# A change to a kernel

A Trainium2 kernel in raw Bass. Each change is traced through the code before it is run; then its result is given, and at the end why.

## The inputs

The reference program's inputs, by name, type and shape:

~~~text
x: float32 [8, 256, 128]
cond_8: float32 [8, 8]
L0_cond_weight: float32 [8, 128, 128]
L0_cond_mask: float32 [128, 128]
L0_cond_bias: float32 [128]
L0_ffn_gate_w: float32 [128, 8]
L0_ffn_Wg: float32 [8, 128, 352]
L0_ffn_Wu: float32 [8, 128, 352]
L0_ffn_Wd: float32 [8, 352, 128]
L0_ffn_Sg: float32 [128, 176]
L0_ffn_Su: float32 [128, 176]
L0_ffn_Sd: float32 [176, 128]
L1_cond_skill_gate: float32 [8, 128, 512]
L1_cond_skill_up: float32 [8, 128, 512]
L1_cond_skill_down: float32 [8, 512, 128]
L1_cond_shared_gate: float32 [128, 512]
L1_cond_shared_up: float32 [128, 512]
L1_cond_shared_down: float32 [512, 128]
L1_ffn_in_proj_w: float32 [384, 128]
L1_ffn_in_proj_b: float32 [384]
L1_ffn_out_proj_w: float32 [128, 128]
L1_ffn_out_proj_b: float32 [128]
L1_ffn_ln1_g: float32 [128]
L1_ffn_ln1_b: float32 [128]
L1_ffn_ln2_g: float32 [128]
L1_ffn_ln2_b: float32 [128]
L1_ffn_wg: float32 [128, 8]
L1_ffn_w1: float32 [8, 128, 512]
L1_ffn_b1: float32 [8, 512]
L1_ffn_w2: float32 [8, 512, 128]
L1_ffn_b2: float32 [8, 128]
~~~

## The kernel

This version passes the check below. Parts that the changes do not touch are left out, as marked.

~~~python
from contextlib import ExitStack
import concourse.bass as bass
from concourse import mybir
import numpy as np
ALU = mybir.AluOpType
ACT = mybir.ActivationFunctionType
AX = mybir.AxisListType
F32 = mybir.dt.float32
F32R = mybir.dt.float32r
F16 = mybir.dt.float16
BF16 = mybir.dt.bfloat16
I32 = mybir.dt.int32
U32 = mybir.dt.uint32
P = 128
B, N, D = 8, 256, 128
T = B * N
NT = T // P
E = 8
# ... lines 19 to 21 left out
F1 = 512
C1 = F1 // P
# ... lines 24 to 29 stand in the diff
BIG = 3.0e38
EPS = 1e-5
SKILL_SCALE = 1.0 / 12.0
BLK = 4
NB = NT // BLK
CONST = {}
_at = 0
for _name, _width in (("ident", P), ("iota", P), ("before", P), ("row_before", P), ("row_same", P),
# ... lines 38 to 42 left out
def shape_constants():
    k = np.arange(P)[:, None]
    m = np.arange(P)[None, :]
    c = np.zeros((P, CONST_W), np.float32)
    def put(name, a):
        c[:, CONST[name][0]:CONST[name][1]] = a
    put("ident", k == m)
    put("iota", m + 0 * k)
    put("before", k < m)
# ... lines 52 to 58 stand in the diff
    put("ones", 1.0)
    put("eye8", np.eye(E).reshape(1, -1) + 0 * k)
    put("own_group", k // E == np.arange(G)[None, :])
    put("repeat8", (k < E) & (m % E == k))
    return c
def block_kernel(nc, xT_d, x_d, cond_d, cw_d, cmask_d, cbias_d, vecs_d, const_d, gate_d, wgu_d, wd_d,
                 sgu_d, sd_d, wexp_d, wsh_d, w1_d, w2_d, b1_d, b2_d, wqkv_d, wo_d, bqkv_d, wg_d, cols1_d, out_d):
    with ExitStack() as ctx:
        def sb(name, shape, dt=F32):
            return ctx.enter_context(nc.sbuf_tensor(name, shape, dt))
        def sem(name):
            return ctx.enter_context(nc.semaphore(name))
        bank = [ctx.enter_context(nc.psum_tensor(f"bank{i}", [P, 512], F32)) for i in range(8)]
# ... lines 72 to 75 left out
        xT = sb("xT", [P, T])
        y_bc = sb("y_bc", [P, B * E])
# ... lines 78 to 85 stand in the diff
        sd = sb("sd", [SC, 2, D])
        wk = [sb(f"wk{k}", [P, 3 * F1]) for k in range(2)]
# ... lines 88 to 91 left out
        wqkv = sb("wqkv", [P, 3 * D])
        wo = sb("wo", [P, D])
        bqkv = sb("bqkv", [P, 3])
        wg = sb("wg", [P, E])
# ... lines 96 to 99 left out
        h0r = sb("h0r", [P, NT, D])
# ... lines 101 to 151 left out
        cols1 = sb("cols1", [P, 2])
        half1 = sb("half1", [P, 2, D])
        x1t = sb("x1t", [P, 2, 2, D])
# ... lines 155 to 160 stand in the diff
        c_ge = sb("c_ge", [P, D])
# ... lines 162 to 179 stand in the diff
        nrm = batches(prod_flat[:, 0:1024])
        part = prod_flat.rearrange("p (a e d) -> p a e d", a=4, e=E // 2)
# ... lines 182 to 184 left out
        rs1 = sb("rs1", [P, 2, BLK])
# ... lines 186 to 188 left out
        shift1 = sb("shift1", [P, 2, BLK])
        y1T = cw[:, :, :, :].rearrange("p a e d -> p (a e) d")
        lg1 = lg
# ... lines 192 to 199 left out
        sm1 = sb("sm1", [P, 6, G])
        gkT = sb("gkT", [P, P])
# ... lines 202 to 208 stand in the diff
                tiles_ctx.enter_context(nc.sbuf_tensor(name, shape, dt)) for name, shape, dt in (
                    ("wgu", [P, E * 2 * F0], F32), ("wd", [P, E, 3, D], F32), ("sgl", [SC, 2, 512], F32),
                    ("ohhi", [P, 2 * NT, SLOT_TILES], F16), ("xg", [P, 4, D], F32), ("hid", [P, 2, 3 * P], F32),
                    ("ysb", [P, 4, D], F32)))
        with ExitStack() as gemma_ctx:
# ... lines 214 to 217 left out
            x1T_hi, x1T_lo = (gemma_ctx.enter_context(nc.sbuf_tensor(f"x1T_{part}", [P, 2, N], F32R))
                              for part in ("hi", "lo"))
            hb_hi, hb_lo = (gemma_ctx.enter_context(nc.sbuf_tensor(f"hb_{part}", [P, 2, 512], F32R))
# ... lines 221 to 226 stand in the diff
        s_dve = sem("dve_chain")
        s_wb, s_h0p, s_r0p, s_h0, s_h0r, s_h0st, s_lgp = (
            sem(n) for n in ("cond_weights", "h0T_product", "h0_rows_product", "h0T_ready",
                             "h0_rows_ready", "h0_rows_stored", "logits_product"))
        s_ssu, s_sde = sem("shared_up_copied"), sem("shared_down_copied")
        s_pool = sem("pool_chain")
        s_castb, s_taken, s_pre, s_dlt, s_edl, s_onehot, s_tab, s_slots, s_pos = (
            sem(n) for n in ("constants_cast", "taken_ready", "prefix_product", "gap_ready",
                             "gap_exp", "onehots_ready", "slot_table_product", "slots_ready",
                             "positions_ready"))
        s_cd, s_ce, s_cr = sem("cond_gap_ready"), sem("cond_exp"), sem("cond_router_ready")
        s_w12p, s_w12, s_cp, s_c8, s_c2p, s_cge = (
            sem(n) for n in ("w12_product", "w12_ready", "c_product", "c_ready",
                             "c_repeat_product", "c_repeat_ready"))
        s_sgp, s_ssl, s_sact, s_sdp, s_xs = (
            sem(n) for n in ("shared_gu", "shared_silu", "shared_act", "shared_down", "xs_ready"))
        s_hpad = sem("hid_padding")
        s_xg = [sem(f"xg_in{i}") for i in range(4)]
        s_X, s_xe, s_G, s_sl, s_hm, s_H, s_he, s_D, s_ye = (
            sem(n) for n in ("xg_turned", "xgT_ready", "gu_product", "silu_ready", "hid_ready",
                             "hid_turned", "hidT_ready", "down_product", "y_ready"))
        s_yst = [sem(f"y_stored{i}") for i in range(4)]
        s_yg = [sem(f"yg_in{i}") for i in range(2)]
        s_half, s_x1, s_x1st, s_x1p, s_x1T = (
            sem(n) for n in ("x1_half", "x1_ready", "x1_stored", "x1_turned", "x1T_ready"))
        s_x1h = sem("x1_half_rows")
        s_wk = [sem(f"skill_gate_up_in{k}") for k in range(2)]
        s_wd = [sem(f"skill_down_in{k}") for k in range(2)]
        s_whi = [sem(f"gate_up_hi{k}") for k in range(3)]
        s_wlo = [sem(f"gate_up_lo{k}") for k in range(2)]
        s_dhi = [sem(f"down_hi{k}") for k in range(3)]
        s_dlo = [sem(f"down_lo{k}") for k in range(2)]
        s_lo0, s_hhi, s_hlo = sem("first_lo"), sem("gemma_hid_hi"), sem("gemma_hid_lo")
# ... lines 260 to 273 stand in the diff
                             "norm2_scaled", "last_final_ready"))
        s_l1, s_gap1, s_e1, s_oh1, s_loc, s_gk, s_gkp, s_gkT, s_bp, s_base = (
            sem(n) for n in ("moe_logits", "moe_gap", "moe_exp", "moe_onehot", "moe_location",
                             "moe_gates", "gates_turned", "gatesT_ready", "bias_product",
                             "base_ready"))
        s_x1g, s_cblk, s_ym, s_fo, s_lgc, s_part, s_psum = (
            sem(n) for n in ("x1_grouped_in", "cblk_ready", "moe_product", "final_ready",
                             "moe_logits_copied", "moe_parts_ready", "moe_parts_summed"))
        s_fsta = sem("out_stored_by_scalar")
        s_fst = [sem(f"out_stored{i}") for i in range(2)]
        group = lambda ap, g: ap[:, P * g:P * g + P]
        block = ctx.enter_context(nc.Block())
        def store_out(engine, batches_of_groups, members, stored):
            for q in batches_of_groups:
                if q < NB - 1:
                    engine.wait_ge(s_fo, q + 1)
                for j in members:
# ... lines 291 to 293 left out
                    engine.dma_start(out_d[:, GN * g:GN * g + GN, :], fin[:, q % 2, j, :]).then_inc(stored[q % 2], 16)
# ... lines 295 to 371 left out
        def _(pool):
            nc.gpsimd.memset(hid[:], 0.0).then_inc(s_hpad, 1)
            pool.wait_ge(s_const, 16)
            nc.gpsimd.tensor_copy(before_b[:], K("before")).then_inc(s_castb, 1)
            nc.gpsimd.tensor_copy(ones_b[:], K("ones")).then_inc(s_castb, 1)
            nc.gpsimd.tensor_copy(ident_b[:], K("ident")).then_inc(s_castb, 1)
            nc.gpsimd.tensor_copy(mask_b[:], K("mask").unsqueeze(1).broadcast_to([P, H, P])).then_inc(s_castb, 1)
# ... lines 379 to 415 left out
            def split_lo(b, k, which, hi, lo, hi_ready, lo_ready):
                pool.wait_ge(hi_ready[k], b + 1)
                nc.gpsimd.tensor_tensor(lo[k][:], wk[k][:, which], hi[k][:].bitcast(F32), ALU.subtract).then_inc(lo_ready[k], 1)
# ... lines 419 to 422 left out
            for b in range(1, B):
                split_lo(b, 1, slice(0, 2 * F1), w_hi, w_lo, s_whi, s_wlo)
                for k in range(2):
                    split_lo(b, k, slice(2 * F1, 3 * F1), d_hi, d_lo, s_dhi, s_dlo)
                if b + 2 < B:
                    gather_results(b + 2)
                for g in range((b - 1) * G // (B - 1), b * G // (B - 1)):
# ... lines 430 to 435 stand in the diff
            def link(ins):
                chain[0] += 1
                ins.then_inc(s_pool, 1)
                pool.wait_ge(s_pool, chain[0])
            def newton_steps(q):
                w, z, v = rs1[:, q % 2], newton[:, q % 2], var_e[:, q % 2]
# ... lines 442 to 446 left out
            def rows(vec):
                return vec.unsqueeze(1).broadcast_to([P, BLK, D])
            def scale_and_shift(q):
# ... lines 450 to 455 stand in the diff
                if q == 0:
                    pool.wait_ge(s_x1g, 16 * B)
                    nc.gpsimd.tensor_tensor(x1g[:], x1g[:], n2_bc.unsqueeze(1).broadcast_to([P, G, D]), ALU.add).then_inc(s_xb, 1)
# ... lines 459 to 477 left out
        def _(act):
            act.wait_ge(s_cond, 80)
            for blk in range(NB):
                act.wait_ge(s_h0p, blk + 1)
                nc.scalar.activation(h0T[:, 512 * blk:512 * blk + 512], bank[blk % 2][:], ACT.Identity,
                                     bias=cbias[:]).then_inc(s_h0, 1)
# ... lines 484 to 530 left out
            def x1T_copy(b, par):
                act.wait_ge(s_x1p, b + 1)
                nc.scalar.activation(x1T_hi[:, par], bank[6 + par][:, 0:N], ACT.Copy).then_inc(s_x1T, 1)
            def split_hi(b, k, raw, first=False):
# ... lines 535 to 537 left out
                nc.scalar.activation(w_hi[k][:], raw[:, 0:2 * F1], ACT.Copy).then_inc(s_whi[k], 1)
            def gelu(b, hh, ring):
# ... lines 540 to 542 left out
                nc.scalar.activation(gl[:, hh % 2], bank[hh % 2][:], ACT.Gelu_apprx_tanh).then_inc(s_gl, 1)
            def z_copy(b):
# ... lines 545 to 550 stand in the diff
                    act.wait_ge(s_dn, b * 6 - 6 + 2 * (k + 1))
                nc.scalar.activation(d_hi[k][:], raw[:, 2 * F1:], ACT.Copy).then_inc(s_dhi[k], 1)
            def hid_hi(b, hh, ring):
                act.wait_ge(s_m1, b * 6 + (hh + 1))
                if ring:
                    act.wait_ge(s_dn, b * 6 + (hh - 1))
                nc.scalar.activation(hb_hi[:, hh % 2], hb[:, hh % 2], ACT.Copy).then_inc(s_hhi, 1)
            def act_row(b, par, first=False, last=False):
                for hh in range(6):
                    if hh == 2 and not first:
                        z_copy(b - 1)
                    if hh > 0:
                        hid_hi(b, hh - 1, not (first and hh <= 2))
                    elif not first:
                        hid_hi(b - 1, 5, True)
                    gelu(b, hh, not (first and hh < 2))
                    if hh < 2 and not first:
# ... lines 568 to 573 stand in the diff
                        split_hi(b + 1, 1, wk[1])
            act.wait_ge(s_D, SLOT_TILES)
            for k, raw in enumerate((*wk, wsh)):
                split_hi(0, k, raw, first=True)
                split_down_hi(0, k, raw, first=True)
            nc.scalar.activation(warm[:], cbias[:], ACT.Gelu_apprx_tanh)
            act.wait_ge(s_w12p, 1)
            for i in range(2):
                nc.scalar.activation(W12[:, 512 * i:512 * i + 512], bank[2 + i][:], ACT.Copy).then_inc(s_w12, 1)
            x1T_copy(0, 0)
            act.wait_ge(s_c2p, 1)
            nc.scalar.activation(c_ge[:], bank[5][:, 0:P], ACT.Copy).then_inc(s_cge, 1)
            act_row(0, 0, first=True)
            act_row(1, 1)
            with act.Fori(1, B // 2 - 1) as bp:
                for u in range(2):
                    act_row(bp * 2 + u, u)
# ... lines 591 to 640 stand in the diff
            nc.scalar.activation(gkT[:], bank[3][:, 0:P], ACT.Copy).then_inc(s_gkT, 1)
            def normalise2(q):
# ... lines 643 to 645 left out
                for j in range(BLK):
                    nc.scalar.activation(nrm2[:, q % 2, j], macc[:, q % 2, j], ACT.Identity,
                                         bias=shift1[:, q % 2, j:j + 1], scale=rs1[:, q % 2, j:j + 1]).then_inc(s_nr2, 1)
            def base_copy(blk):
                act.wait_ge(s_bp, blk + 1)
                nc.scalar.activation(base[:, BLK * blk:BLK * blk + BLK],
                                     bank[4 + blk][:].rearrange("p (g d) -> p g d", g=BLK), ACT.Copy).then_inc(s_base, 1)
            base_copy(0)
            act.wait_ge(s_gk, 1)
            for g in range(G):
# ... lines 656 to 658 left out
                for e in range(E // 2):
                    nc.scalar.activation(part[:, g % 4, e], bank[2 * (g % 4) + 1][:, D * e:D * e + D], ACT.Copy,
                                         scale=gk[:, g, E // 2 + e:E // 2 + e + 1]).then_inc(s_part, 1)
# ... lines 662 to 671 left out
        def _(pe):
            ident = K("ident")
            mm = nc.tensor.matmul
# ... lines 675 to 680 left out
            def keep_warm(count, target, source):
                for _ in range(count):
                    mm(target[:], source[:, 0:P], source[:, 0:BLK * P], start=True, stop=True)
            mask_flat = mask_b[:].rearrange("p h k -> p (h k)")
# ... lines 685 to 855 left out
            def gemma_down(b, hh, first):
# ... lines 857 to 862 left out
                for c in range(2):
# ... lines 864 to 866 left out
                    mm(o, d_hi[k][:, a:a + P], hb_hi[:, hh % 2, n], start=(hh == 0 and c == 0), stop=False,
                       skip_group_check=True)
# ... lines 869 to 871 left out
                last.then_inc(s_dn, 1)
# ... lines 873 to 884 left out
            mm(bank[5][:, 0:D], K("repeat8")[0:E], c_e[:], start=True, stop=True).then_inc(s_c2p, 1)
            pe.wait_ge(s_w12, 2)
            pe_row(0, 0, first=True)
# ... lines 888 to 891 left out
            pe_row(B - 2, 0)
            pe_row(B - 1, 1, last=True)
# ... lines 894 to 991 stand in the diff
                   skip_group_check=True)
            pe.wait_ge(s_oh1, 1)
            flat = lambda t: t[:].rearrange("p g e -> p (g e)")
            mm(bank[2][:, 0:P], rowm["row_before"][:], flat(tsum_b), start=True, stop=False)
            mm(bank[2][:, 0:P], rowm["row_same"][:], flat(exb), start=False, stop=False)
            mm(bank[2][:, 0:P], rowm["row_same_before"][:], flat(oh1b), start=False, stop=True).then_inc(s_loc, 1)
            keep_warm(3, bank[3], mask_flat)
            pe.wait_ge(s_gk, 1)
            pe.transpose(bank[3][:, 0:P], flat(gk), ident).then_inc(s_gkp, 1)
            pe.wait_ge(s_gkT, 1)
            pe.wait_ge(s_cblk, 1)
            for blk in range(NB):
                for j in range(BLK):
                    last = mm(bank[4 + blk][:, P * j:P * j + P], gkT[:], cblk[:, BLK * blk + j], start=False, stop=True,
                              skip_group_check=True)
# ... lines 1007 to 1017 left out
        def _(dve):
            v = nc.vector
            chain = [0]
            def link(ins):
                chain[0] += 1
                ins.then_inc(s_dve, 1)
                dve.wait_ge(s_dve, chain[0])
            def row(ap, n):
                return ap.unsqueeze(1).broadcast_to([P, n, ap.shape[-1]])
            def col(ap, n=E):
                return ap.unsqueeze(2).broadcast_to([P, ap.shape[-1], n])
# ... lines 1029 to 1035 left out
            def row_stats(src, q):
                for j in range(BLK):
                    chain[0] += 1
                    v.bn_stats(st1[:, q % 2, j], src[:, q % 2, j]).then_inc(s_dve, 1)
                return chain[0]
            def row_moments(q, stats):
                dve.wait_ge(s_dve, stats)
                for j in range(BLK):
                    ins = v.bn_aggr(mv1[:, q % 2, j], st1[:, q % 2, j])
                link(ins)
                chain[0] += 1
                v.tensor_scalar(var_e[:, q % 2], mv1[:, q % 2, :, 1], EPS, None, ALU.add).then_inc(s_dve, 1)
                return chain[0]
            def first_guess(q, variances):
                dve.wait_ge(s_dve, variances)
                w = rs1[:, q % 2]
                link(v.tensor_scalar(w.bitcast(I32), var_e[:, q % 2].bitcast(I32), 1, None, ALU.logical_shift_right))
                return v.tensor_scalar(w.bitcast(I32), w.bitcast(I32), -1.0, float(0x5f3759df), ALU.mult, ALU.add)
            def moments(src, q):
                return first_guess(q, row_moments(q, row_stats(src, q)))
            def last_normalise(src, out, q):
                w, z, h = rs1[:, q % 2], newton[:, q % 2], half_var[:, q % 2]
                link(v.tensor_scalar(h, var_e[:, q % 2], -0.5, None, ALU.mult))
                for _ in range(3):
                    link(v.tensor_tensor(z, w, w, ALU.mult))
                    link(v.tensor_tensor(z, z, h, ALU.mult))
                    link(v.scalar_tensor_tensor(out=w, in0=z, scalar=1.5, in1=w, op0=ALU.add, op1=ALU.mult))
                for j in range(BLK):
                    ins = v.tensor_scalar(out[:, q % 2, j], src[:, q % 2, j], mv1[:, q % 2, j, 0:1],
                                          rs1[:, q % 2, j:j + 1], ALU.subtract, ALU.mult)
                return ins
# ... lines 1067 to 1289 left out
            for k, raw in enumerate((*wk, wsh)):
                split_lo(0, k, raw, s_lo0)
                dve.wait_ge(s_dhi[k], 1)
                v.tensor_tensor(d_lo[k][:], raw[:, 2 * F1:], d_hi[k][:].bitcast(F32), ALU.subtract).then_inc(s_lo0, 1)
# ... lines 1294 to 1298 left out
            dve_row(0, 0, 64, None, first=True)
# ... lines 1300 to 1303 left out
            dve_row(B - 2, 0, 64 * (B // 2), B - 2)
            dve_row(B - 1, 1, None, None, last=True)
# ... lines 1306 to 1371 stand in the diff
            dve.wait_ge(s_e1, 1)
            first_max(e1[:], G, sm1[:, 1], sm1[:, 2], oh1[:], Q[:])
# ... lines 1374 to 1380 left out
            dve.sem_inc(s_oh1, 1)
# ... lines 1382 to 1389 left out
            v.tensor_tensor(gk[:], oh1[:], col(sm1[:, 4]), ALU.mult).then_inc(s_gk, 1)
# ... lines 1391 to 1422 left out
            for j in range(BLK):
                v.tensor_tensor(nrg2[:, q % 2, j], nrm2[:, q % 2, j], g2_bc, ALU.mult).then_inc(s_dve, 1)
# ... lines 1425 to 1428 left out
def kernel(**a):
# ... lines 1430 to 1439 left out
    def gemma(gate, up, down):
        d = np.moveaxis(down.reshape(-1, C1, P, D), 2, 1).reshape(-1, P, C1 * D)
        return np.concatenate([gate.reshape(-1, D, F1), up.reshape(-1, D, F1), d], axis=2)
    c = {k[3:]: v for k, v in a.items() if k.startswith("L1_")}
    ins = {
        "xT": x.T,
        "x_rows": x,
        "cond": a["cond_8"],
# ... lines 1448 to 1454 stand in the diff
        "wgu": np.moveaxis(np.concatenate([a["L0_ffn_Wg"], a["L0_ffn_Wu"]], axis=2), 1, 0).reshape(D, E * 2 * F0),
        "wd": wd,
        "sgu": np.concatenate([a["L0_ffn_Sg"], a["L0_ffn_Su"]], axis=1),
# ... lines 1458 to 1480 left out
~~~

## The check

Each version is built for the chip and then run in the instruction-level simulator with its race detector on. The run must end, and the outputs must be finite and agree with the reference within bounds. A version can fail by a data race, a semaphore race, a deadlock, NaN or inf, wrong values, a read of memory that it has not written, or a refusal by the build. The simulator fills memory that was never written with NaN and refuses most reads of bytes that still belong to an earlier tile. The race detector takes semaphore waits and drains, with what follows from them, as order. Queue order serves between TensorE's matmuls and transposes, except in the row-tile case below; on another engine it does not order a compute instruction's write after an earlier compute instruction's read, whatever the distance. It also counts as data races, when nothing orders them, two engines on one PSUM bank and 32-partition quadrant, reads included; two matmuls from different row tiles of one tiling mode into one bank and quadrant; and two Pool instructions in which different Q7 cores both read or both write the same 16 partitions, the cores being counted from each operand's start partition. A wait on an engine's compute instruction covers its earlier compute instructions. Most reads of SBUF or PSUM bytes last written under another tensor's name are refused, padding included.

## Change 1, to the kernel above

~~~diff
--- before.py
+++ after.py
@@ -24,6 +24,7 @@
 C2 = 512 // P
 H, HD = 4, 32
 G, GN = 16, 16
+SUB, SN = 4, 4
 CAP = T // E
 SLOT_TILES = 2 * T // P + E - 1
 ROUNDS = -(-SLOT_TILES // 4)
@@ -52,7 +53,7 @@
     put("row_before", k // GN < m // GN)
     put("row_same", k // GN == m // GN)
     put("row_same_before", (k // GN == m // GN) & (k < m))
-    put("mask", np.where((k - m) % GN == 0, 0.0, -1.0e30))
+    put("mask", np.where((k - m) % SN == 0, 0.0, -1.0e30))
     put("token", k + P * np.arange(NT)[None, :])
     put("tile_start", P * np.arange(SLOT_TILES)[None, :] + 0 * k)
     put("restart", (np.arange(E * G)[None, :] % G != 0) + 0 * k)
@@ -78,8 +79,8 @@
         cw = sb("cw", [P, 2, E, P])
         cmask = sb("cmask", [P, P])
         cbias = sb("cbias", [P, 1])
-        vecs = sb("vecs", [P, 5, P])
-        cbias_bc, bv_bc, bo_bc, g2_bc, n2_bc = (vecs[:, i, :] for i in range(5))
+        vecs = sb("vecs", [P, 4, P])
+        cbias_bc, bo_bc, g2_bc, n2_bc = (vecs[:, i, :] for i in range(4))
         const = sb("const", [P, CONST_W])
         gate_w = sb("gate_w", [P, E])
         sgu = sb("sgu", [P, 2 * FS])
@@ -155,6 +156,7 @@
         gl = acts[:, 0:2]
         hb = acts[:, 2:4]
         zT = xT
+        zS = h0r[:].rearrange("p t d -> p (t d)")
         W12 = wbt[:].rearrange("p b d -> p (b d)")
         b1w2 = acts[:, 0:2].rearrange("p a (e d) -> p (a e) d", e=E // 2)
         c_e = sb("c_e", [E, D])
@@ -162,18 +164,16 @@
         qT = h0T
         bq_s = sb("bq_s", [P, 1])
         kz = w12in[:, :, :, :, :].rearrange("p a e c d -> p (a e c d)").rearrange(
-            "p (g h k) -> p g h k", g=G, h=H)
+            "p (g s h k) -> p g s h k", g=G, s=SUB, h=H)
         mask_b = sb("mask_b", [P, H, P], BF16)
         ident_b = sb("ident_b", [P, P], BF16)
-        nmax = sb("nmax", [P, 2, H])
-        pr = gl.rearrange("p a (h k) -> p a h k", h=H)
-        den = sb("den", [P, 2, H])
-        rden = sb("rden", [P, 2, H])
-        prT = hb
+        smax = sb("smax", [P, 2, BLK * H])
+        pr = gl.rearrange("p a (j k) -> p a j k", k=HD)
+        den = sb("den", [P, 2, BLK * H])
+        rden = sb("rden", [P, 2, BLK * H])
         vv = xs
         def batches(buffer):
             return buffer.rearrange("p (a j d) -> p a j d", a=2, j=BLK)
-        att = batches(wk[0][:, 0:1024])
         attT = wk[1][:, 0:1024].rearrange("p (a n) -> p a n", a=2)
         res = batches(wsh[:, 0:1024])
         prod_flat = prod[:].rearrange("p a e d -> p (a e d)")
@@ -202,7 +202,7 @@
         base = xs
         macc = batches(acts[:, 0:2].rearrange("p a n -> p (a n)"))
         fin = batches(acts[:, 2:4].rearrange("p a n -> p (a n)"))
-        nrm2 = att
+        nrm2 = batches(wk[0][:, 0:1024])
         nrg2 = batches(wk[1][:, 0:1024])
         with ExitStack() as tiles_ctx:
             wgu, wd, sgl, ohhi, xg, hid, ysb = (
@@ -221,6 +221,7 @@
                             for part in ("hi", "lo"))
         x1g = sb("x1g", [P, G, D])
         cblk = sb("cblk", [P, G, D])
+        pz = sb("pz", [P, 2, BLK * H, P])
         s_xT, s_cond, s_const, s_gate, s_sh, s_exp0, s_fold, s_wsh, s_attw = (
             sem(n) for n in ("xT_in", "cond_in", "const_in", "gate_in", "shared_in", "experts_in",
                              "fold_in", "gemma_shared_in", "attention_in"))
@@ -260,14 +261,14 @@
         s_x1lo, s_b1w2, s_words = sem("x1T_lo_ready"), sem("b1_w2_terms"), sem("expert_words")
         s_gu1, s_gl, s_m1, s_dn, s_z = (
             sem(n) for n in ("gemma_gu", "gelu_ready", "gemma_hid", "gemma_down", "z_ready"))
+        s_zs = sem("z_by_subgroup")
         s_kz0, s_bq, s_qkp, s_qk, s_kk, s_ka = (
             sem(n) for n in ("kz_zeroed", "bq_scaled", "qk_product", "q_ready", "keys_ready_vector", "keys_ready_scalar"))
-        s_S, s_V, s_nm, s_vv, s_pr, s_rd, s_PT, s_pe, s_O, s_att = (
-            sem(n) for n in ("scores_product", "v_product", "score_max", "v_ready", "probs_ready",
-                             "rden_ready", "probs_turned", "probsT_ready", "o_product", "att_ready"))
-        s_AT, s_ae, s_Y, s_res, s_YT, s_yT = (
-            sem(n) for n in ("att_turned", "attT_ready", "proj_product", "residual_ready",
-                             "y1_turned", "y1T_ready"))
+        s_S, s_V, s_shift, s_vv, s_exp, s_rd, s_pn, s_pz0, s_pz, s_O = (
+            sem(n) for n in ("scores_product", "v_product", "scores_shifted", "v_ready", "probs_exp",
+                             "rden_ready", "probs_scaled", "probs_blocks_zeroed", "probs_turned", "o_product"))
+        s_ae, s_Y, s_res, s_YT, s_yT = (
+            sem(n) for n in ("attT_ready", "proj_product", "residual_ready", "y1_turned", "y1T_ready"))
         s_seed, s_rs1, s_nr1, s_nr1v, s_xb, s_acc, s_seed2, s_rs2, s_nr2, s_fov = (
             sem(n) for n in ("norm1_seed", "norm1_scale_ready", "norm1_scaled", "norm1_last_scaled",
                              "x1_plus_bias", "moe_accumulated", "norm2_seed", "norm2_scale_ready",
@@ -430,6 +431,8 @@
                     nc.gpsimd.memset(kz[:, g], 0.0).then_inc(s_kz0, 1)
             pool.wait_ge(s_cge, 1)
             pool.wait_ge(s_dn, 6 * B)
+            for par in range(2):
+                nc.gpsimd.memset(pz[:, par], 0.0).then_inc(s_pz0, 1)
             nc.gpsimd.tensor_tensor(cblk[:], c_ge[:].unsqueeze(1).broadcast_to([P, G, D]),
                                     K("own_group").unsqueeze(2).broadcast_to([P, G, D]), ALU.mult).then_inc(s_cblk, 1)
             chain = [0]
@@ -450,6 +453,11 @@
                 newton_steps(q)
                 link(nc.gpsimd.tensor_tensor(shift1[:, q % 2], mv1[:, q % 2, :, 0], rs1[:, q % 2], ALU.mult))
                 return nc.gpsimd.tensor_scalar(shift1[:, q % 2], shift1[:, q % 2], -1.0, None, ALU.mult)
+            for blk in range(NB):
+                pool.wait_ge(s_rd, blk + 1)
+                t = pr[:, blk % 2]
+                nc.gpsimd.tensor_tensor(t, t, rden[:, blk % 2].unsqueeze(2).broadcast_to([P, BLK * H, HD]),
+                                        ALU.mult).then_inc(s_pn, 1)
             for q in range(NB - 1):
                 pool.wait_ge(s_seed, q + 1)
                 scale_and_shift(q).then_inc(s_rs1, 1)
@@ -545,6 +553,13 @@
                 act.wait_ge(s_dn, b * 6 + 6)
                 nc.scalar.activation(zT[:].rearrange("p (g l n) -> p g l n", g=G, l=B)[:, :, bass.ds(b, 1), :].rearrange("p g a n -> p g (a n)"),
                                      bank[4][:, 0:N].rearrange("p (g n) -> p g n", g=G), ACT.Copy).then_inc(s_z, 1)
+            def subgroup_columns(b):
+                return zS.rearrange("p (t l n) -> p t l n", t=G * SUB, l=B)[:, :, bass.ds(b, 1), :].rearrange("p t a n -> p t (a n)")
+            def z_regroup(b):
+                act.wait_ge(s_z, b + 1)
+                rows_of_b = zT[:].rearrange("p (g l n) -> p g l n", g=G, l=B)[:, :, bass.ds(b, 1), :].rearrange("p g a n -> p g (a n)")
+                nc.scalar.activation(subgroup_columns(b).rearrange("p (g s) n -> p g s n", s=SUB),
+                                     rows_of_b.rearrange("p g (s n) -> p g s n", s=SUB), ACT.Copy).then_inc(s_zs, 1)
             def split_down_hi(b, k, raw, first=False):
                 act.wait_ge(s_wd[k] if k < 2 else s_wsh, 16 * b + 16)
                 if not first:
@@ -568,6 +583,8 @@
                         split_down_hi(b, hh, wk[hh])
                     if hh == 3 and not last:
                         split_hi(b + 1, 0, wk[0])
+                    if hh == 3 and not first:
+                        z_regroup(b - 1)
                     if hh == 4 and not last:
                         x1T_copy(b + 1, 1 - par)
                     if hh == 5 and not last:
@@ -591,50 +608,67 @@
             act_row(B - 2, 0)
             act_row(B - 1, 1, last=True)
             hid_hi(B - 1, 5, True)
+            act.wait_ge(s_dn, 6 * B)
+            nc.scalar.activation(subgroup_columns(B - 1), bank[4][:, 0:N].rearrange("p (t n) -> p t n", n=SN),
+                                 ACT.Copy).then_inc(s_zs, 1)
             z_copy(B - 1)
             act.wait_ge(s_attw, 80)
             act.wait_ge(s_bq, 1)
-            for blk in range(NB):
+            def qkv_out(blk):
+                c = slice(512 * blk, 512 * blk + 512)
                 act.wait_ge(s_qkp, blk + 1)
-                nc.scalar.activation(qT[:, 512 * blk:512 * blk + 512], bank[2 * (blk % 2)][:], ACT.Identity,
+                nc.scalar.activation(qT[:, c], bank[2 * (blk % 2)][:], ACT.Identity,
                                      bias=bq_s[:], scale=HD ** -0.5).then_inc(s_qk, 1)
                 act.wait_ge(s_kz0, G)
                 for h in range(2):
                     a = HD * h
                     nc.scalar.activation(
-                        kz[a:a + HD, BLK * blk:BLK * blk + BLK, h, :],
-                        bank[2 * (blk % 2) + 1][a:a + HD, :].rearrange("p (g k) -> p g k", g=BLK),
+                        kz[a:a + HD, BLK * blk:BLK * blk + BLK, :, h, :].rearrange("p g s k -> p (g s) k"),
+                        bank[2 * (blk % 2) + 1][a:a + HD, :].rearrange("p (t k) -> p t k", k=HD),
                         ACT.Identity, bias=bqkv[a:a + HD, 1:2]).then_inc(s_ka, 1)
-            for i in range(G + 10):
-                if i < G:
-                    act.wait_ge(s_nm, i + 1)
-                    if i >= 2:
-                        act.wait_ge(s_PT, i - 1)
-                        act.wait_ge(s_rd, i - 1)
-                    for h in range(H):
-                        nc.scalar.activation(pr[:, i % 2, h], bank[i % 2][:, P * h:P * h + P], ACT.Exp,
-                                             bias=nmax[:, i % 2, h:h + 1],
-                                             accum_out=den[:, i % 2, h:h + 1]).then_inc(s_pr, 1)
-                if i % BLK == 2 and i >= 6 and (i - 6) // BLK < NB:
-                    q = (i - 6) // BLK
-                    act.wait_ge(s_AT, q + 1)
-                    if q >= 2:
-                        act.wait_ge(s_Y, q - 1)
-                    nc.scalar.activation(attT[:, q % 2], bank[5][:], ACT.Copy).then_inc(s_ae, 1)
-                if i % BLK == 3 and i >= 11:
-                    q = (i - 11) // BLK
-                    if q < NB - 1:
-                        act.wait_ge(s_rs1, q + 1)
-                    if q >= 2:
-                        act.wait_ge(s_YT, q - 1)
-                    for j in range(BLK if q < NB - 1 else 0):
-                        nc.scalar.activation(nrm[:, q % 2, j], res[:, q % 2, j], ACT.Identity,
-                                             bias=shift1[:, q % 2, j:j + 1], scale=rs1[:, q % 2, j:j + 1]).then_inc(s_nr1, 1)
-                if i % BLK == 0 and i >= 12:
-                    q = (i - 12) // BLK
-                    act.wait_ge(s_YT, q + 1)
-                    nc.scalar.activation(y1T[:, BLK * q:BLK * q + BLK], bank[7][:].rearrange("p (g k) -> p g k", g=BLK),
-                                         ACT.Identity, bias=cols1[:, 1:2], scale=cols1[:, 0:1]).then_inc(s_yT, 1)
+                act.wait_ge(s_V, blk + 1)
+                nc.scalar.activation(vv[:, BLK * blk:BLK * blk + BLK],
+                                     bank[4 + blk % 2][:].rearrange("p (t d) -> p t d", t=BLK), ACT.Copy).then_inc(s_vv, 1)
+            def exponent(blk):
+                act.wait_ge(s_shift, blk + 1)
+                t = pr[:, blk % 2].rearrange("p j k -> p (j k)")
+                nc.scalar.activation(t, t, ACT.Exp).then_inc(s_exp, 1)
+            def values_out(blk):
+                act.wait_ge(s_O, blk + 1)
+                if blk >= 2:
+                    act.wait_ge(s_Y, blk - 1)
+                nc.scalar.activation(attT[:, blk % 2], bank[2 + blk % 2][:], ACT.Identity,
+                                     bias=bqkv[:, 2:3]).then_inc(s_ae, 1)
+            def normalise1(q):
+                act.wait_ge(s_rs1, q + 1)
+                if q >= 2:
+                    act.wait_ge(s_YT, q - 1)
+                for j in range(BLK):
+                    nc.scalar.activation(nrm[:, q % 2, j], res[:, q % 2, j], ACT.Identity,
+                                         bias=shift1[:, q % 2, j:j + 1], scale=rs1[:, q % 2, j:j + 1]).then_inc(s_nr1, 1)
+            def y1T_out(q):
+                act.wait_ge(s_YT, q + 1)
+                nc.scalar.activation(y1T[:, BLK * q:BLK * q + BLK], bank[6 + q % 2][:].rearrange("p (g k) -> p g k", g=BLK),
+                                     ACT.Identity, bias=cols1[:, 1:2], scale=cols1[:, 0:1]).then_inc(s_yT, 1)
+            qkv_out(0)
+            qkv_out(1)
+            exponent(0)
+            qkv_out(2)
+            exponent(1)
+            qkv_out(3)
+            values_out(0)
+            exponent(2)
+            values_out(1)
+            exponent(3)
+            normalise1(0)
+            values_out(2)
+            y1T_out(0)
+            normalise1(1)
+            values_out(3)
+            y1T_out(1)
+            normalise1(2)
+            y1T_out(2)
+            y1T_out(3)
             act.wait_ge(s_gap1, 1)
             nc.scalar.activation(e1[:], t8[:], ACT.Exp).then_inc(s_e1, 1)
             act.wait_ge(s_gkp, 1)
@@ -894,98 +928,119 @@
             gemma_down(B - 1, 4, False)
             gemma_down(B - 1, 5, False)
             pe.wait_ge(s_attw, 80)
-            pe.wait_ge(s_z, B)
-            for blk in range(NB):
+            pe.wait_ge(s_zs, B)
+            def qkv(blk):
                 if blk >= 2:
                     pe.wait_ge(s_qk, blk - 1)
+                    pe.wait_ge(s_ka, 2 * (blk - 1))
                     pe.wait_ge(s_kk, 2 * (blk - 1))
-                    pe.wait_ge(s_ka, 2 * (blk - 1))
                     pe.wait_ge(s_vv, blk - 1)
                 for i in range(2):
-                    last = mm(bank[2 * (blk % 2) + i][:], wqkv[:, D * i:D * i + D], zT[:, 512 * blk:512 * blk + 512],
+                    last = mm(bank[2 * (blk % 2) + i][:], wqkv[:, D * i:D * i + D], zS[:, 512 * blk:512 * blk + 512],
                               start=True, stop=True)
                 last.then_inc(s_qkp, 1)
                 for j in range(BLK):
-                    last = mm(bank[4 + blk % 2][:, P * j:P * j + P], group(zT, BLK * blk + j), wqkv[:, 2 * D:3 * D],
+                    last = mm(bank[4 + blk % 2][:, P * j:P * j + P], group(zS, BLK * blk + j), wqkv[:, 2 * D:3 * D],
                               start=True, stop=True)
                 last.then_inc(s_V, 1)
-            pe.wait_ge(s_qk, NB)
-            pe.wait_ge(s_kk, 2 * NB)
-            pe.wait_ge(s_ka, 2 * NB)
-            pe.wait_ge(s_vv, NB)
-            for i in range(G + 10):
-                g = i
-                if g < G:
-                    if g >= 2:
-                        pe.wait_ge(s_pr, H * (g - 1))
-                    mm(bank[g % 2][:], group(qT, g), kz[:, g].rearrange("p h k -> p (h k)"), start=True, stop=False)
-                    mm(bank[g % 2][:], ident_b[:], mask_b[:].rearrange("p h k -> p (h k)"),
-                       start=False, stop=True).then_inc(s_S, 1)
-                g = i - 1
-                if 0 <= g < G:
-                    pe.wait_ge(s_pr, H * (g + 1))
-                    if g >= 2:
-                        pe.wait_ge(s_pe, g - 1)
+            score_bank = [bank[i] for i in (6, 7, 0, 1)]
+            def scores(blk):
+                pe.wait_ge(s_qk, blk + 1)
+                pe.wait_ge(s_ka, 2 * (blk + 1))
+                pe.wait_ge(s_kk, 2 * (blk + 1))
+                if blk == 2:
+                    pe.wait_ge(s_qk, NB - 1)
+                mm(score_bank[blk][:], ident_b[:], mask_flat, start=True, stop=False, skip_group_check=True)
+                for j in range(BLK):
+                    g = BLK * blk + j
+                    for s in range(SUB):
+                        a = HD * s
+                        last = mm(score_bank[blk][a:a + HD, P * j:P * j + P], qT[:, P * g + a:P * g + a + HD],
+                                  kz[:, g, s].rearrange("p h k -> p (h k)"), start=False, stop=True, skip_group_check=True)
+                last.then_inc(s_S, 1)
+            def by_row(ap):
+                return ap.rearrange("p (s l n) -> p l s n", s=SUB, l=B)
+            def values(blk):
+                pe.wait_ge(s_pz, SUB * (blk + 1))
+                pe.wait_ge(s_vv, blk + 1)
+                if blk < 2:
+                    pe.wait_ge(s_ka, 2 * NB)
+                    pe.wait_ge(s_kk, 2 * NB)
+                if blk >= 2:
+                    pe.wait_ge(s_ae, blk - 1)
+                for j in range(BLK):
+                    g = BLK * blk + j
                     for h in range(H):
-                        last = pe.transpose(bank[2 + g % 2][:, P * h:P * h + P], pr[:, g % 2, h], ident)
-                    last.then_inc(s_PT, 1)
-                g = i - 2
-                if 0 <= g < G:
-                    pe.wait_ge(s_pe, g + 1)
-                    if g >= 1:
-                        pe.wait_ge(s_att, g)
-                    for h in range(H):
-                        last = mm(bank[4][:, HD * h:HD * h + HD], prT[:, g % 2, P * h:P * h + P], vv[:, g, HD * h:HD * h + HD],
-                                  start=True, stop=True)
-                    last.then_inc(s_O, 1)
-                if i % BLK == 2 and i >= 6 and (i - 6) // BLK < NB:
-                    q = (i - 6) // BLK
-                    pe.wait_ge(s_att, BLK * (q + 1))
-                    if q >= 1:
-                        pe.wait_ge(s_ae, q)
-                    for j in range(BLK):
-                        last = pe.transpose(bank[5][:, P * j:P * j + P], att[:, q % 2, j], ident)
-                    last.then_inc(s_AT, 1)
-                if i % BLK == 3 and i >= 7 and (i - 7) // BLK < NB:
-                    q = (i - 7) // BLK
-                    if q >= 1:
-                        pe.wait_ge(s_res, q)
-                    for j in range(BLK):
-                        mm(bank[6][:, P * j:P * j + P], group(zT, BLK * q + j), ident, start=(j == 0), stop=False,
-                           skip_group_check=True)
-                    if q == NB - 1:
-                        keep_warm(2, bank[0], mask_flat)
-                    pe.wait_ge(s_ae, q + 1)
-                    for j in range(BLK):
-                        last = mm(bank[6][:, P * j:P * j + P], attT[:, q % 2, P * j:P * j + P], wo[:], start=False,
-                                  stop=True, skip_group_check=True)
-                    last.then_inc(s_Y, 1)
-                if i % BLK == 0 and i >= 12:
-                    q = (i - 12) // BLK
-                    if q < NB - 1:
-                        pe.wait_ge(s_nr1, BLK * (q + 1))
-                    else:
-                        keep_warm(12, bank[0], mask_flat)
-                        pe.wait_ge(s_nr1v, 1)
-                    if q >= 1:
-                        pe.wait_ge(s_lgc, q)
-                    for j in range(BLK):
-                        last = pe.transpose(bank[7][:, P * j:P * j + P], nrm[:, q % 2, j], ident)
-                    last.then_inc(s_YT, 1)
-                if i % BLK == 1 and i >= 13:
-                    q = (i - 13) // BLK
-                    if q == NB - 1:
-                        keep_warm(3, bank[0], mask_flat)
-                    pe.wait_ge(s_yT, q + 1)
-                    for g in range(BLK * q, BLK * q + BLK):
-                        last = mm(bank[7][:, E * (g % BLK):E * (g % BLK) + E], y1T[:, g], wg[:], start=True, stop=True)
-                    last.then_inc(s_l1, 1)
+                        a = HD * h
+                        last = mm(bank[2 + blk % 2][a:a + HD, P * j:P * j + P], vv[:, g, a:a + HD],
+                                  by_row(pz[:, blk % 2, H * j + h]), start=True, stop=True)
+                last.then_inc(s_O, 1)
+            def project(q):
+                if q == 0:
+                    pe.wait_ge(s_z, B)
+                if q < 2:
+                    pe.wait_ge(s_vv, NB)
+                if q >= 2:
+                    pe.wait_ge(s_res, q - 1)
+                for j in range(BLK):
+                    mm(bank[4 + q % 2][:, P * j:P * j + P], group(zT, BLK * q + j), ident, start=(j == 0), stop=False,
+                       skip_group_check=True)
+                pe.wait_ge(s_ae, q + 1)
+                for j in range(BLK):
+                    last = mm(bank[4 + q % 2][:, P * j:P * j + P], attT[:, q % 2, P * j:P * j + P], wo[:], start=False,
+                              stop=True, skip_group_check=True)
+                last.then_inc(s_Y, 1)
+            def turn_y(q):
+                if q < NB - 1:
+                    pe.wait_ge(s_nr1, BLK * (q + 1))
+                else:
+                    keep_warm(8, bank[2], mask_flat)
+                    pe.wait_ge(s_nr1v, 1)
+                if q >= 2:
+                    pe.wait_ge(s_lgc, q - 1)
+                for j in range(BLK):
+                    last = pe.transpose(bank[6 + q % 2][:, P * j:P * j + P], nrm[:, q % 2, j], ident)
+                last.then_inc(s_YT, 1)
+            def router(q):
+                if q == NB - 1:
+                    keep_warm(3, bank[2], mask_flat)
+                pe.wait_ge(s_yT, q + 1)
+                for g in range(BLK * q, BLK * q + BLK):
+                    last = mm(bank[6 + q % 2][:, E * (g % BLK):E * (g % BLK) + E], y1T[:, g], wg[:], start=True, stop=True)
+                last.then_inc(s_l1, 1)
+            qkv(0)
+            qkv(1)
+            scores(0)
+            qkv(2)
+            scores(1)
+            qkv(3)
+            scores(2)
+            scores(3)
+            values(0)
+            project(0)
+            values(1)
+            project(1)
+            turn_y(0)
+            values(2)
+            project(2)
+            router(0)
+            turn_y(1)
+            values(3)
+            project(3)
+            router(1)
+            turn_y(2)
+            router(2)
+            turn_y(3)
+            router(3)
             def moe_product(g):
                 for i in range(2):
                     last = mm(bank[2 * (g % 4) + i][:], y1T[:, g], W12[:, 512 * i:512 * i + 512], start=True, stop=True)
                 last.then_inc(s_ym, 1)
             moe_product(0)
             for g in range(G):
+                if g == 0:
+                    pe.wait_ge(s_res, NB)
+                    pe.wait_ge(s_lgc, NB - 1)
                 if g == G - BLK:
                     pe.wait_ge(s_lgc, NB)
                 mm(bank[4 + g // BLK][:, P * (g % BLK):P * (g % BLK) + P], y1T[:, g], ident, start=(g % BLK == 0), stop=False,
@@ -1306,66 +1361,75 @@
             hid_lo(B - 1, 5, True)
             dve.wait_ge(s_attw, 80)
             v.tensor_scalar(bq_s[:], bqkv[:, 0:1], HD ** -0.5, None, ALU.mult).then_inc(s_bq, 1)
-            for blk in range(NB):
+            def keys_out(blk):
                 dve.wait_ge(s_qkp, blk + 1)
                 dve.wait_ge(s_kz0, G)
                 for h in range(2, 4):
                     a = HD * h
                     v.tensor_scalar(
-                        kz[a:a + HD, BLK * blk:BLK * blk + BLK, h, :],
-                        bank[2 * (blk % 2) + 1][a:a + HD, :].rearrange("p (g k) -> p g k", g=BLK),
+                        kz[a:a + HD, BLK * blk:BLK * blk + BLK, :, h, :].rearrange("p g s k -> p (g s) k"),
+                        bank[2 * (blk % 2) + 1][a:a + HD, :].rearrange("p (t k) -> p t k", k=HD),
                         bqkv[a:a + HD, 1:2], None, ALU.add).then_inc(s_kk, 1)
-                dve.wait_ge(s_V, blk + 1)
-                v.tensor_tensor(vv[:, BLK * blk:BLK * blk + BLK], bank[4 + blk % 2][:].rearrange("p (t d) -> p t d", t=BLK),
-                                row(bv_bc, BLK), ALU.add).then_inc(s_vv, 1)
-            for i in range(G + 10):
-                g = i
-                if g < G:
-                    dve.wait_ge(s_S, g + 1)
-                    if g >= 2:
-                        dve.wait_ge(s_pr, H * (g - 1))
-                    v.tensor_reduce(nmax[:, g % 2], bank[g % 2][:].rearrange("p (h k) -> p h k", h=H), AX.X, ALU.max,
-                                    negate=True).then_inc(s_nm, 1)
-                g = i - 1
-                if 0 <= g < G:
-                    dve.wait_ge(s_pr, H * (g + 1))
-                    if g >= 2:
-                        dve.wait_ge(s_att, g - 1)
-                    v.reciprocal(rden[:, g % 2], den[:, g % 2]).then_inc(s_rd, 1)
-                    dve.wait_ge(s_PT, g + 1)
-                    if g >= 2:
-                        dve.wait_ge(s_O, g - 1)
-                    v.tensor_copy(prT[:, g % 2], bank[2 + g % 2][:]).then_inc(s_pe, 1)
-                if i % BLK == 0 and 8 <= i < G + BLK:
-                    stats = row_stats(res, (i - 8) // BLK)
-                g = i - 2
-                if 0 <= g < G:
-                    dve.wait_ge(s_O, g + 1)
-                    dve.wait_ge(s_rd, g + 1)
-                    if g >= 2 * BLK:
-                        dve.wait_ge(s_AT, g // BLK - 1)
-                    v.tensor_tensor(att[:, (g // BLK) % 2, g % BLK].rearrange("p (h d) -> p h d", h=H),
-                                    bank[4][:, 0:P].rearrange("p (h d) -> p h d", h=H),
-                                    col(rden[:, g % 2], HD), ALU.mult).then_inc(s_att, 1)
-                if i % BLK == 0 and 8 <= i < G + BLK:
-                    variances = row_moments((i - 8) // BLK, stats)
-                    first_guess((i - 8) // BLK, variances).then_inc(s_seed, 1)
-                if i % BLK == 3 and i >= 7 and (i - 7) // BLK < NB:
-                    q = (i - 7) // BLK
-                    dve.wait_ge(s_Y, q + 1)
-                    if q >= 2:
-                        dve.wait_ge(s_nr1, BLK * (q - 1))
-                    link(v.tensor_tensor(res[:, q % 2], bank[6][:].rearrange("p (g d) -> p g d", g=BLK),
-                                         row(bo_bc, BLK), ALU.add))
-                    dve.sem_inc(s_res, 1)
-                    if q == NB - 1:
-                        link(moments(res, q))
-                        last_normalise(res, nrm, q).then_inc(s_nr1v, 1)
-                if i % BLK == 1 and i >= 13:
-                    q = (i - 13) // BLK
-                    dve.wait_ge(s_l1, q + 1)
-                    v.tensor_copy(lg1[:, BLK * q:BLK * q + BLK], bank[7][:, 0:BLK * E].rearrange(
-                        "p (g e) -> p g e", g=BLK)).then_inc(s_lgc, 1)
+            score_bank = [bank[i] for i in (6, 7, 0, 1)]
+            def shift_scores(blk):
+                dve.wait_ge(s_S, blk + 1)
+                scored = score_bank[blk][:].rearrange("p (j k) -> p j k", k=HD)
+                link(v.tensor_reduce(smax[:, blk % 2], scored, AX.X, ALU.max))
+                if blk >= 2:
+                    dve.wait_ge(s_pz, SUB * (blk - 1))
+                v.tensor_tensor(pr[:, blk % 2], scored, col(smax[:, blk % 2], HD), ALU.subtract).then_inc(s_shift, 1)
+            def denominators(blk):
+                dve.wait_ge(s_exp, blk + 1)
+                link(v.tensor_reduce(den[:, blk % 2], pr[:, blk % 2], AX.X, ALU.add))
+                v.reciprocal(rden[:, blk % 2], den[:, blk % 2]).then_inc(s_rd, 1)
+            def turn_probs(blk):
+                dve.wait_ge(s_pn, blk + 1)
+                dve.wait_ge(s_pz0, 2)
+                if blk >= 2:
+                    dve.wait_ge(s_O, blk - 1)
+                for s in range(SUB):
+                    a = HD * s
+                    v.transpose(pz[a:a + HD, blk % 2, :, a:a + HD], pr[a:a + HD, blk % 2]).then_inc(s_pz, 1)
+            def residual(q):
+                dve.wait_ge(s_Y, q + 1)
+                if q >= 2:
+                    dve.wait_ge(s_nr1, BLK * (q - 1))
+                link(v.tensor_tensor(res[:, q % 2], bank[4 + q % 2][:].rearrange("p (g d) -> p g d", g=BLK),
+                                     row(bo_bc, BLK), ALU.add))
+                dve.sem_inc(s_res, 1)
+                if q < NB - 1:
+                    moments(res, q).then_inc(s_seed, 1)
+                else:
+                    link(moments(res, q))
+                    last_normalise(res, nrm, q).then_inc(s_nr1v, 1)
+            def logits_out(q):
+                dve.wait_ge(s_l1, q + 1)
+                v.tensor_copy(lg1[:, BLK * q:BLK * q + BLK], bank[6 + q % 2][:, 0:BLK * E].rearrange(
+                    "p (g e) -> p g e", g=BLK)).then_inc(s_lgc, 1)
+            keys_out(0)
+            keys_out(1)
+            shift_scores(0)
+            keys_out(2)
+            denominators(0)
+            shift_scores(1)
+            keys_out(3)
+            turn_probs(0)
+            denominators(1)
+            shift_scores(2)
+            turn_probs(1)
+            denominators(2)
+            shift_scores(3)
+            turn_probs(2)
+            denominators(3)
+            residual(0)
+            turn_probs(3)
+            residual(1)
+            residual(2)
+            logits_out(0)
+            logits_out(1)
+            residual(3)
+            logits_out(2)
+            logits_out(3)
             dve.wait_ge(s_lgc, NB)
             link(v.tensor_reduce(sm1[:, 0], lg1[:], AX.X, ALU.max))
             v.tensor_tensor(t8[:], lg1[:], col(sm1[:, 0]), ALU.subtract).then_inc(s_gap1, 1)
@@ -1448,7 +1512,7 @@
         "cw": a["L0_cond_weight"].transpose(2, 0, 1),
         "cmask": a["L0_cond_mask"].T,
         "cbias": a["L0_cond_bias"].reshape(D, 1),
-        "vecs": np.stack([a["L0_cond_bias"], c["ffn_in_proj_b"][2 * D:], c["ffn_out_proj_b"], c["ffn_ln2_g"],
+        "vecs": np.stack([a["L0_cond_bias"], c["ffn_out_proj_b"], c["ffn_ln2_g"],
                           c["ffn_ln2_b"]]),
         "consts": shape_constants(),
         "gate_w": a["L0_ffn_gate_w"],
~~~

### Trace

1. The hunks in order.
 - SUB = 4, SN = 4 are added; the mask period goes from 16 to 4.
 - `vecs` drops from 5 to 4 rows, without `bv_bc`; the host stack matches.
 - `zS` becomes a flat view of `h0r`. `kz` is re-viewed as [P,16,4,4,32]. `pr` becomes [P,2,16,32] over `gl`. `smax`, `den` and `rden` are [P,2,16]. `att` goes, and `nrm2` is now over `wk[0]`.
 - `pz` [P,2,16,128] is new, allocated after the gemma tensors. Semaphores `s_zs`, `s_shift`, `s_exp`, `s_pn`, `s_pz0`, `s_pz` are new.
 - Pool zeroes `pz` and scales `pr`.
 - ACT gets `z_regroup` and a direct copy of the last row into `zS` before `z_copy(B - 1)`, then a new attention order.
 - PE waits `s_zs` in place of `s_z`, with a new order over banks 0 to 7.
 - DVE gets shift, denominators, turn, residual and logits functions.

2. Mask and sizes. `zS` column = 32t + 4l + n with t = 4g + s. Within a 32-block the same token position means equal index mod 4, so `(k - m) % SN` is right, and 32 is a multiple of 4. `kz` holds 16·4·4·32 = 8192 elements, the old 16·4·128. In the write, g steps 512 and s steps 128, so `(g s)` merges; the bank side gives 512/32 = 16 blocks. These fit.

3. Count of `s_zs`. `act_row(b)` calls `z_regroup(b - 1)` at hh == 3 unless first: rows 1 to 7 give 7 increments. The direct copy `subgroup_columns(B - 1)` gives the eighth, and PE's `pe.wait_ge(s_zs, B)` asks 8. In row b, `z_copy(b - 1)` at hh == 2 takes `s_z` to b, and the regroup waits for b, which meets the same-engine read after write. Shapes: output [P,16,4,4], input [P,16,16] split (4,4). Whether every earlier reader of `h0r` is done before row 1 depends on left-out lines.

4. The end of the gemma rows on ACT:
 `act.wait_ge(s_dn, 6 * B)`
 `nc.scalar.activation(subgroup_columns(B - 1), bank[4][:, 0:N]..., ACT.Copy).then_inc(s_zs, 1)`
 `z_copy(B - 1)`
 The body of `z_copy` reads `bank[4][:, 0:N]` and increments `s_z`. So bank 4 has two ACT reads, and only the first precedes the eighth `s_zs` increment.

5. Does PE wait for the second read before it reuses bank 4? Its lines are `pe.wait_ge(s_attw, 80)`, `pe.wait_ge(s_zs, B)`, then the definitions, then `qkv(0)`. With blk = 0 the `if blk >= 2` waits are skipped. Two matmuls go to `bank[0]` and `bank[1]`. Then `mm(bank[4 + blk % 2][:, P * j:P * j + P], group(zS, ...), ...)` with blk % 2 = 0 writes `bank[4]` columns 0 to 511, all partitions. `s_attw` counts weight loads, which ACT itself awaits only after `z_copy`.

6. Could `s_z` be waited elsewhere? The only PE wait on it printed is in `project(0)`: `pe.wait_ge(s_z, B)`, after all four `qkv` calls. A wait on the direct copy covers earlier ACT instructions, not the later `z_copy`. The old `pe.wait_ge(s_z, B)` ahead of the products was exactly this order, and the diff removes it. Columns 0:256 of bank 4 are therefore read by ACT and overwritten by PE with nothing between. The Trainium skill's PSUM page says a TensorE write and a ScalarE read on one bank and quadrant at once collide, even at disjoint columns, and that the hardware does not arbitrate. Here the columns also coincide, so late reads would put V products into `zT` for row 7. Two 512-column matmuls ahead of the write give time, not order.

7. Other bank reuse.
 - `scores(2)` on bank 0 waits `s_qk` 3, `s_ka` 6, `s_kk` 6: the readers of blk 2 are done.
 - `values(0)` on bank 2 waits `s_ka` 8, and ACT's Q read of blk 3 precedes those.
 - `project(0)` on bank 4 waits `s_vv` 4.
 - `project(2)` waits `s_res` 1.
 - `turn_y(2)` on bank 6 waits `s_lgc` 1.
 These hold.

8. Scores and values. The mask matmul with start=True covers the bank; the 32-row matmuls after it use start=False, K = 128, so there is one row tile and different column tiles only. The bits are set, so they add. `pr` blocks turn into diagonal blocks of `pz`, the rest zeroed under `s_pz0` 2. `by_row` reorders (s l n) to (l s n), which is `zT`'s order, and the bias `bqkv[:, 2:3]` replaces the V bias because each probability row sums to 1. The load of `bqkv` is left out.

9. `pz` bytes. Pool waits `s_dn` 6B before the memset, so the gemma operands beneath are spent. `pr` in place: DVE shift, ACT exponent (`s_shift`), DVE sum (`s_exp`), Pool scale (`s_rd`), DVE turn (`s_pn`); `shift_scores(2)` waits `s_pz` 4. `turn_probs(2)` waits `s_O` 1. Ordered.

10. Deadlock by hand. `scores(0)` → `shift_scores(0)` → `exponent(0)` → `qkv_out(2)`; `scores(1)` needs only blk 1's outputs; `qkv(3)` needs `s_kk` 4, already given. Pool's four scalings need `s_rd` 4, and `denominators(3)` precedes `residual(0)`, so `s_seed` is served afterwards. `turn_y(0)` needs `s_nr1` 4, from `normalise1(0)` after `exponent(3)`. The chain runs out to `router(3)`; no cycle.

11. Weighing. The unordered pair on bank 4, ACT's `z_copy(B - 1)` read against PE's V product in `qkv(0)`, is in the printed code on every schedule, and a detector that takes waits and drains, with what follows from them, as order should report it. Corrupted values would come only from an actual overlap or a late read, so they rank below. Left-out readers of `h0r` are a lesser uncertainty. The forecast is a data race on PSUM bank 4.

Verdict before the run: it fails with a data race (chance of passing: 6 in 100).

### Result

The version failed with a data race.

~~~text
PsumBankConflict: PSUM bank conflict (core 0): PE WRITE(bank4) and the earlier Activation READ(bank4) both use PSUM bank 4, partitions 0-31, and nothing orders them: the earlier instruction is Activation instruction #263 and engine PE is only synchronized with Activation instructions through #262.
Prior Instruction I-1632 : ACT Activation wait:S[gemma_down]>=48 out=[dt.float32@xT_set+112:[[2048, 128], [128, 16], [1, 16]]] in=[dt.float32@bank4_set:[[512, 128], [1, 256]], 0, 1, 0] func=ActivationFunctionType.Copy  update:S[z_ready]++1
Current Instruction I-3581 :  PE Matmult out=[dt.float32@bank4_set:[[512, 128], [1, 128]]] in=[dt.float32@wqkv_set+256:[[384, 128], [1, 128]], dt.float32@h0r_set:[[2048, 128], [1, 128]]] start_tensor_calc=True stop_tensor_calc=True tile_size=(128, 128) tile_position=(0, 0) 
~~~

## Trying a fix

Steps 4 to 6 found this fault. Activation instruction #263 is `z_copy(B - 1)`, with `s_dn` at 48 and the `z_ready` increment. PE is synchronized through #262, the direct copy that gives the eighth `s_zs`. The Matmult is the first V product in `qkv(0)`, which needs `s_z` at `B` before bank 4.

~~~diff
--- before.py
+++ after.py
@@ -940,4 +940,6 @@
                               start=True, stop=True)
                 last.then_inc(s_qkp, 1)
+                if blk == 0:
+                    pe.wait_ge(s_z, B)
                 for j in range(BLK):
                     last = mm(bank[4 + blk % 2][:, P * j:P * j + P], group(zS, BLK * blk + j), wqkv[:, 2 * D:3 * D],
~~~

`z_copy(B - 1)` brings `s_z` to 8, so the wait orders its read before the first V product; Q and K of block 0 still need only `s_zs`. That copy waits only on `s_dn` at 48, already issued by PE, so no cycle arises. No count or space changes, and the wait in `project(0)` stays harmless. The remaining risk is a second fault that the first one hid, in the left-out readers of `h0r` or in the new softmax chain. Chance of passing: 85 in 100.

The patched version passed the check.

The run confirms that a wait for `s_z` at `B` before the V products of `qkv(0)` orders the pair, and no second fault showed; the patched version was not run on a chip. The patch cures the fault. The Q and K products of block 0 still need no wait for `z_copy(B - 1)`. By the code, calling `z_copy(B - 1)` before the direct copy would also order the pair, but it would put the Q and K products after that copy too; this was not run.

## Why change 1 failed

The rule is in the check: two engines on one PSUM bank and quadrant need an order, reads included, and a wait on a compute instruction covers that one, the earlier compute instructions of its engine and what these waited for, but not a later one of its engine. Before the change, `pe.wait_ge(s_z, B)` stood ahead of all the products and covered the last ACT read of bank 4.

On a chip the hazard is real: the PSUM page of the Trainium skill says a TensorE write overlapping a ScalarE read collides without arbitration. Here the columns overlap too, so a late read would also take V products. Whether they overlap in time was not run.

The trace in hindsight. The forecast was right, and steps 4 to 6 decided it.

Step 3 left open the earlier readers of `h0r`, and step 8 the load of `bqkv`; both rest on left-out lines. Step 9's claim that the gemma operands under `pz` are spent rests on allocations partly left out. The patched version keeps `zS` on `h0r`, the `bqkv` bias and the `pz` memset, so the check accepts them. It also bears out steps 7 and 10 on the other banks and the wait order, for the simulator.

To carry over. When a wait is replaced by one on an earlier instruction of the same engine, list every access that the old wait covered and check that each later access that conflicts with one of them, in PSUM or in SBUF, is still ordered after it, by the new wait or by another.
